# A change to a kernel

A Trainium2 kernel in raw Bass. Each change is traced through the code before it is run; then its result is given, and at the end why.

## The reference

~~~python
import numpy as np
import jax
import jax.numpy as jnp
def _softmax(x, axis=-1):
    return jax.nn.softmax(x, axis=axis)
def _gelu(x):
    return jax.nn.gelu(x, approximate=True)
def _silu(x):
    return jax.nn.silu(x)
def _sigmoid(x):
    return jax.nn.sigmoid(x)
def _layernorm(x, axis=-1, eps=1e-05):
    m = jnp.mean(x, axis=axis, keepdims=True)
    v = jnp.var(x, axis=axis, keepdims=True)
    return (x - m) / jnp.sqrt(v + eps)
def _scatter_add(tgt, idx, src, axis=0):
    return tgt.at[idx].add(src)
def _segment_sum(src, seg, n):
    return jax.ops.segment_sum(src, seg, n)
kernel_name = 'mk_gnn_ffn_d1_gnn_r8_dd4e93'
def setup_inputs(seed: int=0):
    np.random.seed(seed)
    _w = jnp.asarray
    def _rec_inputs():
        import jax
        import jax.numpy as jnp
        _gk = jax.random.key(seed)
        x = -0.0003713 + 1 * jax.random.normal(jax.random.fold_in(_gk, 1), (6250, 256), jnp.float32)
        src = jax.random.randint(jax.random.fold_in(_gk, 2), (100000,), 0, 6250, jnp.int32)
        dst = jax.random.randint(jax.random.fold_in(_gk, 3), (100000,), 0, 6250, jnp.int32)
        _o = jnp.argsort(dst, stable=True)
        src = src[_o]
        dst = dst[_o]
        edge_weight = jax.random.uniform(jax.random.fold_in(_gk, 12), (100000,), jnp.float32, 0.0, 0.999999)
        return (x, src, dst, edge_weight)
    x, src, dst, edge_weight = _rec_inputs()
    def _L0_gnn_setup():
        import jax, jax.numpy as jnp
        import numpy as np
        N = 6250
        D = 256
        E = 200000
        BN_EPS = 1e-05
        def gcn_conv(x, src, dst, w, W, b, n):
            xw = x @ W
            deg = jax.ops.segment_sum(w, dst, num_segments=n)
            dinv = jnp.where(deg > 0, jax.lax.rsqrt(deg), 0.0)
            norm = dinv[src] * w * dinv[dst]
            out = jax.ops.segment_sum(xw[src] * norm[:, None], dst, num_segments=n)
            return out + b
        key = jax.random.key(seed)
        ks = jax.random.split(key, 9)
        x = jax.random.normal(ks[0], (N, D), dtype=jnp.float32)
        edge_index = jax.random.randint(ks[1], (2, E), 0, N, dtype=jnp.int64)
        edge_weight = jax.random.uniform(ks[2], (E,), dtype=jnp.float32)
        s = 1.0 / np.sqrt(D)
        W1 = jax.random.uniform(ks[3], (D, D), minval=-s, maxval=s, dtype=jnp.float32)
        b1 = jnp.zeros((D,), dtype=jnp.float32)
        W2 = jax.random.uniform(ks[4], (D, D), minval=-s, maxval=s, dtype=jnp.float32)
        b2 = jnp.zeros((D,), dtype=jnp.float32)
        gamma = jnp.ones((D,), dtype=jnp.float32)
        beta = jnp.zeros((D,), dtype=jnp.float32)
        return {'x': x, 'edge_index': edge_index, 'edge_weight': edge_weight, 'W1': W1, 'b1': b1, 'W2': W2, 'b2': b2, 'gamma': gamma, 'beta': beta}
    _L0_gnn_all = _L0_gnn_setup()
    _L0_gnn_in = {k: v for k, v in _L0_gnn_all.items() if k in ('W1', 'b1', 'W2', 'b2', 'gamma', 'beta')}
    del _L0_gnn_all
    def _L0_ffn_setup():
        import jax, jax.numpy as jnp
        import numpy as np
        B, T, D, H, E = (16, 512, 256, 512, 8)
        key = jax.random.key(seed)
        ks = jax.random.split(key, 5)
        x = jax.random.normal(ks[0], (B, T, D), dtype=jnp.float32)
        gate_w = jax.random.normal(ks[1], (D, E), dtype=jnp.float32) * 0.02
        gate_b = jnp.zeros((E,), dtype=jnp.float32)
        W1 = jax.random.normal(ks[2], (E, D, H), dtype=jnp.float32) * 0.02
        b1 = jnp.zeros((E, H), dtype=jnp.float32)
        W2 = jax.random.normal(ks[3], (E, H, D), dtype=jnp.float32) * 0.02
        b2 = jnp.zeros((E, D), dtype=jnp.float32)
        return {'x': x, 'gate_w': gate_w, 'gate_b': gate_b, 'W1': W1, 'b1': b1, 'W2': W2, 'b2': b2}
    _L0_ffn_all = _L0_ffn_setup()
    _L0_ffn_in = {k: v for k, v in _L0_ffn_all.items() if k in ('gate_w', 'gate_b', 'W1', 'b1', 'W2', 'b2')}
    del _L0_ffn_all
    return {'x': x, 'src': src, 'dst': dst, 'edge_weight': edge_weight, 'L0_gnn_W1': _L0_gnn_in['W1'], 'L0_gnn_b1': _L0_gnn_in['b1'], 'L0_gnn_W2': _L0_gnn_in['W2'], 'L0_gnn_b2': _L0_gnn_in['b2'], 'L0_gnn_gamma': _L0_gnn_in['gamma'], 'L0_gnn_beta': _L0_gnn_in['beta'], 'L0_ffn_gate_w': _L0_ffn_in['gate_w'], 'L0_ffn_gate_b': _L0_ffn_in['gate_b'], 'L0_ffn_W1': _L0_ffn_in['W1'], 'L0_ffn_b1': _L0_ffn_in['b1'], 'L0_ffn_W2': _L0_ffn_in['W2'], 'L0_ffn_b2': _L0_ffn_in['b2']}
def reference(x, src, dst, edge_weight, L0_gnn_W1, L0_gnn_b1, L0_gnn_W2, L0_gnn_b2, L0_gnn_gamma, L0_gnn_beta, L0_ffn_gate_w, L0_ffn_gate_b, L0_ffn_W1, L0_ffn_b1, L0_ffn_W2, L0_ffn_b2):
    import jax
    import jax.numpy as jnp
    def _L0_gnn_ref(x, edge_index, edge_weight, W1, b1, W2, b2, gamma, beta):
        import jax, jax.numpy as jnp
        import numpy as np
        N = 6250
        D = 256
        E = 200000
        BN_EPS = 1e-05
        def gcn_conv(x, src, dst, w, W, b, n):
            xw = x @ W
            deg = jax.ops.segment_sum(w, dst, num_segments=n)
            dinv = jnp.where(deg > 0, jax.lax.rsqrt(deg), 0.0)
            norm = dinv[src] * w * dinv[dst]
            out = jax.ops.segment_sum(xw[src] * norm[:, None], dst, num_segments=n)
            return out + b
        n = x.shape[0]
        loop = jnp.arange(n, dtype=edge_index.dtype)
        src = jnp.concatenate([edge_index[0], loop])
        dst = jnp.concatenate([edge_index[1], loop])
        w = jnp.concatenate([edge_weight, jnp.ones((n,), dtype=edge_weight.dtype)])
        identity = x
        out = gcn_conv(x, src, dst, w, W1, b1, n)
        out = jax.nn.relu(out)
        out = gcn_conv(out, src, dst, w, W2, b2, n)
        mean = out.mean(axis=0)
        var = out.var(axis=0)
        out = (out - mean) * jax.lax.rsqrt(var + BN_EPS) * gamma + beta
        out = out + identity
        return jax.nn.relu(out)
    def _L0_ffn_ref(x, gate_w, gate_b, W1, b1, W2, b2):
        import jax, jax.numpy as jnp
        import numpy as np
        B, T, D, H, E = (16, 512, 256, 512, 8)
        Bb, Tt, Dd = x.shape
        Ee = gate_w.shape[1]
        xf = x.reshape(-1, Dd)
        N = xf.shape[0]
        logits = xf @ gate_w + gate_b
        probs = jax.nn.softmax(logits, axis=-1)
        top2_vals, top2_idx = jax.lax.top_k(probs, 2)
        cw = jnp.zeros((N, Ee), dtype=xf.dtype).at[jnp.arange(N)[:, None], top2_idx].add(top2_vals)
        def step(acc, params):
            w1, bb1, w2, bb2, we = params
            h = jax.nn.gelu(xf @ w1 + bb1, approximate=False)
            y = h @ w2 + bb2
            return (acc + we[:, None] * y, None)
        out, _ = jax.lax.scan(step, jnp.zeros_like(xf), (W1, b1, W2, b2, cw.T))
        return out.reshape(Bb, Tt, Dd)
    edge_index = jnp.stack([src, dst])
    x = x + _L0_gnn_ref(_layernorm(x, axis=-1), edge_index, edge_weight, L0_gnn_W1, L0_gnn_b1, L0_gnn_W2, L0_gnn_b2, L0_gnn_gamma, L0_gnn_beta)
    x = x + _L0_ffn_ref(_layernorm(x, axis=-1)[None], L0_ffn_gate_w, L0_ffn_gate_b, L0_ffn_W1, L0_ffn_b1, L0_ffn_W2, L0_ffn_b2)[0]
    return x
_drawn_inputs = setup_inputs
def setup_inputs(seed=0):
    import zlib
    import numpy as np
    out = dict(_drawn_inputs(seed))
    spreads = {'L0_gnn_b1': (0.0, 0.1),
     'L0_gnn_b2': (0.0, 0.8),
     'L0_gnn_gamma': (1.0, 0.2),
     'L0_gnn_beta': (0.0, 0.1),
     'L0_ffn_gate_b': (0.0, 0.739),
     'L0_ffn_b1': (0.0, 0.8),
     'L0_ffn_b2': (0.0, 0.538)}
    factors = {'L0_ffn_gate_w': 3.429, 'L0_ffn_W1': 4.916, 'L0_ffn_W2': 4.621}
    for name, (base, spread) in spreads.items():
        noise = np.random.default_rng([zlib.crc32(name.encode()), seed]).standard_normal(out[name].shape)
        drawn = base * np.exp(spread * noise) if base else spread * noise
        out[name] = jnp.asarray(drawn.astype(out[name].dtype))
    for name, factor in factors.items():
        out[name] = (out[name] * factor).astype(out[name].dtype)
    return out
~~~

## The kernel

This version passes the check below. Parts that the changes do not touch are left out, as marked.

~~~python
from contextlib import ExitStack, contextmanager
import concourse.bass as bass
from concourse import mybir
# ... lines 4 to 9 stand in the diff
P = 128
CH = 7
GT = 14
OH = 8
WIN = 448
# ... lines 15 to 18 left out
RW = 256
# ... lines 20 to 22 left out
KEY = 8192
ASLOTS = 7
# ... lines 25 to 32 stand in the diff
    def __init__(self, eng, sem):
        self.eng, self.sem, self.n, self.steps = eng, sem, 0, 0
# ... lines 35 to 39 left out
    def loop(self, count, steps):
        base, before = self.n, self.steps
        with self.eng.Fori(0, count) as i:
            self.n = i * steps + base
            yield i
            assert self.steps - before == steps, (self.steps - before, steps)
        self.n = base + steps * count
def gnn_ffn(nc, x, src, dst, edge_weight, g_W1, g_b1, g_W2, g_b2, g_gamma, g_beta,
            gate_w, gate_b, e_W1, e_b1, e_W2, e_b2, out):
    N, D = x.shape
    E = src.shape[0]
    NX, _, H = e_W1.shape
    KC = D // P
    HC = H // P
    NT = -(-N // P)
    TAIL = N - (NT - 1) * P
    NP = NT * P
    NCH = NT // CH
    ET = -(-E // (P * 2 * GT)) * 2 * GT
    NG = ET // GT
    RB = -(-(ET + 2 * GT) // P)
    EC = RB * P
# ... lines 62 to 64 left out
    NW = NP // WIN
    FT = (2 * N + NX * (P - 1)) // P
    assert NT == NCH * CH and NP == NW * WIN and EFULL == RB - 1 and ET % (2 * OH) == 0 and KC == 2
    DT = DG * GT
    DR = DT * P // RW
# ... lines 70 to 74 left out
    RH = HALO + RW + HALO
# ... lines 76 to 78 left out
    assert all(lo < hi and lo % 2 == 0 for lo, hi in BLOCKS) and NB * STEP <= EC
    assert DR * RW == DT * P and DR <= P and UNITS % ASLOTS == 0
# ... lines 81 to 87 stand in the diff
        def sem(name):
            return ctx.enter_context(nc.semaphore(name))
# ... lines 90 to 95 stand in the diff
        src_rowf, dst_rowf = edge_row[3], edge_row[4]
        dst_lo, dst_hi, dint = edge_row[5], edge_row[6], edge_row[7].bitcast(I32)
        at = 2 * GT * D
        G = arena[:, 0:at]
        S = arena[:, at:at + 2 * GT * P]
# ... lines 101 to 121 left out
        at = 0
        def early(cols, dt=F32):
# ... lines 124 to 142 left out
        in_block = early(DT)
        assert at <= KC * NP
# ... lines 145 to 157 stand in the diff
        pad_a, pad_b = [a[:, 0:PAD] for a in padded]
# ... lines 159 to 174 stand in the diff
        xsT, hT, yb, ys = late(2 * D), late(2 * H), late(2 * D), late(4 * D)
        gate_i = late(FT, I32)
        assert max(at, end) <= KC * NP
        edge_cols = sb("edge_cols", 4 * EC)
        srcT = edge_cols[:, 0:EC].bitcast(I32)
        dstT, wT, dst_rel = [edge_cols[:, n * EC:(n + 1) * EC] for n in (1, 2, 3)]
# ... lines 181 to 186 left out
        gstg = sb("gstg", 2, I32)
        iota = sb("iota", WIN)
        offs = sb("offs", NW)
        dcol = sb("dcol", NW)
# ... lines 191 to 198 stand in the diff
        gw = sb("gw", KC * NX)
        b1g, b2g, gam, bet = [sb(n, D) for n in ("b1g", "b2g", "gam", "bet")]
        gb = sb("gb", NX)
        b2e = sb("b2e", NX * D)
        b1e = sb("b1e", NX * HC)
        deg, dinv, mask, rstd, nmr, sc, nb = [sb(n, NT) for n in ("deg", "dinv", "mask", "rstd", "nmr", "sc", "nb")]
        ln = sb("ln", 2 * D)
        mean_b, scale_b = sb("mean_b", D), sb("scale_b", D)
# ... lines 207 to 215 left out
        cap, capx, endx = sb("cap", NX), sb("capx", NX), sb("endx", NX)
        cap_i = sb("cap_i", NX, I32)
# ... lines 218 to 223 stand in the diff
        def bank(b, cols, n=1):
            return psum[:, b:b + n, :].rearrange("p b f -> p (b f)")[:, 0:cols]
        key_p, iota_p, w_p = bank(7, RH), bank(7, RH + P)[:, RH:RH + P], bank(3, RH)
        ld_edges, ld_const, ld_exp = sem("ld_edges"), sem("ld_const"), sem("ld_exp")
        ld_x = [sem(f"ld_x{n}") for n in range(NCH)]
# ... lines 229 to 234 left out
        b1_turned = sem("b1_turned")
# ... lines 236 to 250 left out
        s_ready, summed, added, agg_done = sem("s_ready"), sem("summed"), sem("added"), sem("agg_done")
        gen_staged, gen_turn, gen_gathered = sem("gen_staged"), sem("gen_turn"), sem("gen_gathered")
        sem_gen_chain, fast_chain = sem("gen_chain"), sem("fast_chain")
        gen_s, gen_summed, gen_added = sem("gen_s"), sem("gen_summed"), sem("gen_added")
        lin_done, lin_used = sem("lin_done"), sem("lin_used")
        src_ready = sem("src_ready")
# ... lines 257 to 272 stand in the diff
        added_out = [sem(f"added_out{n}") for n in range(4)]
        xs_in = [sem(f"xs_in{n}") for n in range(XSLOTS // 2)]
# ... lines 275 to 322 left out
        SLOT_CH = [(NCH + 1) // 2, NCH // 2]
# ... lines 324 to 341 left out
        def slot(n):
            return ring[:, n * D:(n + 1) * D]
        def turned(j):
            return bank((0, 1, 3, 4, 5, 6, 7)[j], D)
# ... lines 346 to 352 stand in the diff
        def tile3(ap, n=CH):
            return ap.rearrange("p (t d) -> p t d", t=n)
        with nc.Block() as block:
            @block.sync
            def _(sp):
# ... lines 358 to 368 left out
                for a, r in ((src, src_h), (dst, dst_h)):
                    rows = a[0:(DR + 1) * RW].rearrange("(p e) -> p e", e=RW)
# ... lines 371 to 436 left out
                for c in range(NCH):
                    sp.wait_ge(lb_used, c + 1)
                    if c < NCH - 1:
                        sp.dma_start(rows_of(out, c), tile3(X[:, c * CH * D:(c + 1) * CH * D])).then_inc(total_set, 16)
                    else:
# ... lines 442 to 452 stand in the diff
                        sp.wait_ge(h_done, n - 3)
                    sp.dma_start(w1s[:, n % 4 * KC * H:(n % 4 + 1) * KC * H].rearrange("p (c h) -> p c h", c=KC),
                                 e_W1[bass.ds(e, 1), :, :].rearrange("e (c p) h -> p (e c) h", p=P)).then_inc(w1_in[n % 4], 16)
                sp.wait_ge(b1_turned, 2)
# ... lines 457 to 460 left out
                for u in range(4):
                    sp.wait_ge(added_out[u], 16 * len(range(u, FT, 4)) + 16)
            @block.gpsimd
            def _(pool):
                chain = Chain(pool, pool_chain)
                g = nc.gpsimd
# ... lines 467 to 474 stand in the diff
                g.memset(every, 1.0)
# ... lines 476 to 483 left out
                g.iota(spare_at, [[P, DT]], base=0, channel_multiplier=1,
                       allow_small_or_imprecise_dtypes=True).then_inc(cells_at, 1)
# ... lines 486 to 493 left out
                general = pool.value_load(flag_i[0:1, 0:1], min_val=0, max_val=1)
# ... lines 495 to 505 left out
                for layer in range(2):
                    for n in range(2):
                        pool.wait_ge(y_stored[n], stored(n, layer))
                    with pool.If(general == 0):
                        for k in range(GG):
# ... lines 511 to 514 left out
                            for j in range(GT):
                                n, t = k % 2 * GT + j, (DG + k) * GT + j
                                pool.indirect_dma_start(
                                    G[:, n * D:(n + 1) * D], None, y_tab[layer],
                                    bass.IndirectOffsetOnAxis(srcT[:, t:t + 1], 0)).then_inc(gathered[n // 2], 16)
                    with pool.Else():
                        with pool.Fori(0, ET) as i:
                            pool.wait_ge(gen_staged, i + (ET * layer + 1))
                            take_turn(gen_turn, i + (ET * layer + 1))
                            pool.indirect_dma_start(
# ... lines 525 to 559 stand in the diff
                    u = n % XSLOTS
                    if n >= XSLOTS:
                        pool.wait_ge(f_turned, n - XSLOTS + 1)
                        pool.wait_ge(row_weights, (n - XSLOTS) * 3 + 2)
                    pool.indirect_dma_start(xs[:, u * DX:(u + 1) * DX], None, rows_x,
                                            bass.IndirectOffsetOnAxis(slot_i[:, n:n + 1], 0)).then_inc(xs_in[u // 2], 16)
# ... lines 566 to 591 left out
            def _(act):
# ... lines 593 to 684 left out
                for c in range(NCH):
# ... lines 686 to 690 left out
                    for q in range(c * CH, (c + 1) * CH):
                        if q >= 12:
                            act.wait_ge(squared, q - 11)
                        a.activation(squares[q % 12], X[:, q * D:(q + 1) * D], ACT.Square,
                                     accum_out=ssq[:, q:q + 1]).then_inc(squared, 1)
                act.wait_ge(var_set, 4)
                a.activation(rstd[:, :], rstd[:, :], ACT.Sqrt).then_inc(sd_set, 1)
                act.wait_ge(lmax_set, 1)
# ... lines 699 to 722 stand in the diff
                    if not isinstance(j, int) or j >= 1:
                        act.wait_ge(o_done, j)
                    for c in range(HC):
                        ins = a.activation(hT[:, slot * H + c * P:slot * H + (c + 1) * P],
# ... lines 727 to 734 stand in the diff
                    if not isinstance(j, int):
                        act.wait_ge(added_out[y], (j - y) * 4 + 16)
                    elif j >= 4:
# ... lines 738 to 743 stand in the diff
            @block.vector
            def _(dve):
                chain, gen_chain, chain_fast = [Chain(dve, x) for x in (dve_chain, sem_gen_chain, fast_chain)]
# ... lines 747 to 996 left out
                def finish_rest(layer, first, chain):
                    for i in range(first, NT):
                        if layer == 1 and i == 1:
                            set_shift(chain)
                        finish(layer, i)
                    if layer == 0:
                        for i in range(NT - TURN_LAG, NT):
                            take_self(1, i, FINISH[0][0][i], 6)
                    else:
                        add_square(NT - 1)
                def aggregate(layer):
                    if layer == 0:
                        for n in range(SETS):
                            dve.wait_ge(self_turned, min(4 * n + 4, NT))
                            for t in range(4 * n, min(4 * n + 4, NT), 2):
                                m = min(2, NT - t)
                                v.tensor_copy(acc[:, :, t * P:(t + m) * P].rearrange("p c (t n) -> p c t n", n=P),
# ... lines 1014 to 1020 stand in the diff
                                v.tensor_scalar(S[:, n * P:(n + 1) * P], iota[:, 0:P], dst_rel[:, t:t + 1],
                                                wT[:, t:t + 1], ALU.is_equal, ALU.mult).then_inc(s_ready, 1)
# ... lines 1023 to 1058 left out
                                finish(layer, i)
                            add_group(k)
# ... lines 1061 to 1080 stand in the diff
                chain(v.tensor_scalar(mean_b[:, :], bank(6, D), 1.0 / N, None, ALU.mult))
                chain(v.tensor_tensor(scale_b[:, :], mean_b[:, :], mean_b[:, :], ALU.mult))
# ... lines 1083 to 1090 left out
                v.tensor_tensor(bet[:, :], bet[:, :], mean_b[:, :], ALU.subtract).then_inc(bn_set, 1)
                for c in range(NCH):
# ... lines 1093 to 1104 stand in the diff
                    xc = X[:, c * CH * D:(c + 1) * CH * D]
                    v.scalar_tensor_tensor(out=xc, in0=ring[:, n0:n0 + CH * D], scalar=0.0, in1=xc,
                                           op0=ALU.max, op1=ALU.add).then_inc(lb_used, 1)
# ... lines 1108 to 1113 left out
                def tt(o, i0, i1, op):
                    chain(v.tensor_tensor(o, i0, i1, op))
                for j in range(CH):
                    q = (NCH - 1) * CH + j
# ... lines 1118 to 1123 stand in the diff
                chain(v.tensor_copy(nmr[:, :], gated[:, :, NX]))
                tt(mask[:, :], nmr[:, :], nmr[:, :], ALU.mult)
                chain(v.scalar_tensor_tensor(out=rstd[:, :], in0=ssq[:, :], scalar=1.0 / D, in1=mask[:, :],
                                             op0=ALU.mult, op1=ALU.subtract))
                v.tensor_scalar(rstd[:, :], rstd[:, :], 0.0, LN_EPS, ALU.max, ALU.add).then_inc(var_set, 1)
# ... lines 1129 to 1141 stand in the diff
                v.tensor_scalar(by_choice[:, :, 1], red[:, :], -1.0, float(NX), ALU.mult, ALU.add)
                tt(by_tile(sel1), by_tile(sA), per_tile(red), ALU.is_equal)
# ... lines 1144 to 1191 left out
                chain(v.tensor_scalar(sel1[:, 0:2 * NT].bitcast(I32), pos_i, P - 1, None, ALU.bitwise_and))
                chain(v.tensor_scalar(sel2[:, 0:2 * NT].bitcast(I32), pos_i, P.bit_length() - 1, None,
# ... lines 1194 to 1199 stand in the diff
                        dve.wait_ge(hot_used, c - HOTS + 1)
                    rows, at, node = hot_parts(c)
                    by_slot = iota7.rearrange("p (n t) -> p n t", t=CH)
                    v.tensor_tensor(at, by_slot[:, 0:FT], pos_hi[:, rows].unsqueeze(1).broadcast_to([P, FT, CH]),
                                    ALU.is_equal).then_inc(hot_at, 1)
# ... lines 1205 to 1218 stand in the diff
                chain(v.tensor_scalar(sB[:, 1:FT], sB[:, 1:FT], 16.0, None, ALU.mult))
                v.tensor_copy(gate_i[:, 1:FT], sB[:, 1:FT]).then_inc(slots_set, 1)
                def expert_of(j):
                    return dve.value_load(texp_i[0:1, bass.ds(j, 1)], min_val=0, max_val=NX - 1)
                def take_in(j, u):
                    static = isinstance(j, int)
# ... lines 1225 to 1237 left out
                def ffn_step(j, u):
                    static = isinstance(j, int)
# ... lines 1240 to 1251 left out
            def _(pe):
# ... lines 1253 to 1480 left out
                m.matmul(bank(3, 8), ident[:, :], zeros[:, 0:8], start=True, stop=True).then_inc(logit_done, 1)
# ... lines 1482 to 1505 stand in the diff
                    ins.then_inc(f_turned, 1)
                def hidden(j, s, s4):
                    pe.wait_ge(w1_in[s4], j // 4 * 16 + 16 if isinstance(j, int) else (j - s4) * 4 + 16)
# ... lines 1509 to 1515 left out
                def output(j, s, e):
                    pe.wait_ge(h_act, j + 1)
                    for c in range(HC):
# ... lines 1519 to 1534 stand in the diff
                        pe.wait_ge(yb_ready, j - 1)
# ... lines 1536 to 1557 left out
~~~

## The check

Each version is built for the chip and then run in the instruction-level simulator with its race detector on. The run must end, and the outputs must be finite and agree with the reference within bounds. A version can fail by a data race, a semaphore race, a deadlock, NaN or inf, wrong values, a read of memory that it has not written, or a refusal by the build. The simulator fills memory that was never written with NaN and refuses most reads of bytes that still belong to an earlier tile. The race detector takes semaphore waits and drains, with what follows from them, as order. Queue order serves between TensorE's matmuls and transposes, except in the row-tile case below; on another engine it does not order a compute instruction's write after an earlier compute instruction's read, whatever the distance. It also counts as data races, when nothing orders them, two engines on one PSUM bank and 32-partition quadrant, reads included; two matmuls from different row tiles of one tiling mode into one bank and quadrant; and two Pool instructions in which different Q7 cores both read or both write the same 16 partitions, the cores being counted from each operand's start partition. A wait on an engine's compute instruction covers its earlier compute instructions. Most reads of SBUF or PSUM bytes last written under another tensor's name are refused, padding included.

## Change 1, to the kernel above

~~~diff
--- before.py
+++ after.py
@@ -4,6 +4,7 @@
 F32 = mybir.dt.float32
 I32 = mybir.dt.int32
 BF16 = mybir.dt.bfloat16
+F16 = mybir.dt.float16
 ALU = mybir.AluOpType
 ACT = mybir.ActivationFunctionType
 AX_X = mybir.AxisListType.X
@@ -25,8 +26,8 @@
 XSLOTS = 8
 XLEAD = 6
 SLACK = 80
-SCALED = 3
 HOTS = 3
+PART = 2
 LN_EPS = 1e-05
 BN_EPS = 1e-05
 class Chain:
@@ -81,7 +82,7 @@
     assert CELLS + DT * P < 2 ** 24 and MAXIN % 8 == 0 and MAXIN < HALO
     pairs = nc.dram_tensor("pair_weights", (CELLS + DT * P, 1), F32, kind="Internal").ap()
     y_tab = [nc.dram_tensor(f"conv{n}_rows", (NP, D), F32, kind="Internal").ap() for n in range(2)]
-    rows_x = nc.dram_tensor("rows_for_experts", (NP + P, D + 4), F32, kind="Internal").ap()
+    rows_x = nc.dram_tensor("rows_for_experts", (NP + P, D + 6), F32, kind="Internal").ap()
     with ExitStack() as ctx:
         def sb(name, cols, dt=F32):
             return ctx.enter_context(nc.sbuf_tensor(name, [P, cols], dt))
@@ -90,6 +91,7 @@
         X = sb("X", NT * D)
         ACC = sb("ACC", KC * NP)
         arena = sb("arena", NX * (KC * H + HC * D))
+        tmp = sb("tmp", 2 * D)
         acc = ACC[:, :].rearrange("p (c n) -> p c n", c=KC)
         edge_row = [arena[:, n * EC:(n + 1) * EC] for n in range(8)]
         src_row, dst_row, w_row = edge_row[0].bitcast(I32), edge_row[1].bitcast(I32), edge_row[2]
@@ -145,13 +147,14 @@
         at = 0
         def late(cols, dt=F32):
             nonlocal at
-            n = -(-cols // 2) if dt == BF16 else cols
+            n = -(-cols // 2) if dt in (BF16, F16) else cols
             at += n
             a = ACC[:, at - n:at]
             return a if dt == F32 else a.bitcast(dt)[:, 0:cols]
-        DX = D + 4
+        DX = D + 6
         T8 = NT * NX
-        XN = late(2 * CH * DX)
+        PARTS = -(-NCH // PART)
+        assert P * PART * CH <= 2 ** 11 and PARTS * FT <= 512
         PAD = 32 * NX
         prob, sel1, sel2, expd = [late(T8) for _ in range(4)]
         padded = [late(PAD + T8) for _ in range(2)]
@@ -159,16 +162,17 @@
         sA, sB = [a[:, PAD:PAD + T8] for a in padded]
         ends = [late(2 * NX) for _ in range(2)]
         member = prob[:, 0:-(-T8 // 2)].bitcast(BF16)[:, 0:T8]
-        pos, texp_f, texp_i, tile_past = late(2 * NT), late(FT), late(FT, I32), late(FT)
-        choice = late(4 * NT)
-        tile_b = late(2 * NT, BF16)
+        pos, texp_f, texp_i, tile_past = late(2 * NT), late(FT), late(FT, I32), late(FT * (NX - 1))
+        choice = late(6 * NT)
+        node_at = tmp[:, CH * P // 2:CH * P // 2 + NT].bitcast(F16)
+        by_part = padded[1][:, 0:PARTS * FT]
         pos_i = prob[:, 0:2 * NT].bitcast(I32)
         pos_lo, pos_hi = [prob[:, n * NT:(n + 1) * NT].bitcast(BF16) for n in (2, 3)]
         slot_i = prob[:, 4 * NT:4 * NT + FT].bitcast(I32)
         ffn_at = at
-        hot_lo = [late(CH * P, BF16) for _ in range(HOTS)]
-        hot_hi = [late(CH * FT, BF16) for _ in range(HOTS)]
-        hot_node = [late(CH * 2 * FT, BF16) for _ in range(HOTS)]
+        hot_lo = [late(CH * P, F16) for _ in range(HOTS)]
+        hot_hi = [late(CH * FT, F16) for _ in range(HOTS)]
+        hot_node = [late(CH * FT, F16) for _ in range(HOTS)]
         end = at
         at = ffn_at
         xs = late(XSLOTS * DX)
@@ -191,8 +195,7 @@
         ident, ones, not_pad = [sb(n, P) for n in ("ident", "ones", "not_pad")]
         zeros = sb("zeros", D)
         turns = sb("turns", 4)
-        tmp = sb("tmp", 2 * D)
-        rank8, place, spare = sb("rank8", NX), sb("place", 1), sb("spare", 1)
+        rank8, spare = sb("rank8", NX), sb("spare", 1)
         iota7 = tmp[:, 0:CH * P // 2].bitcast(BF16)
         tile_at = sb("tile_at", FT)
         W1g, W2g = sb("W1g", KC * D), sb("W2g", KC * D)
@@ -218,6 +221,7 @@
         wab, wcol = sb("wab", 4), sb("wcol", 4)
         dscr = sb("dscr", 1)
         NC = NX + 1
+        node_f = sb("node_f", 2 * NT)
         gate_mean = sb("gate_mean", KC * NC)
         squares = [G[:, 4 * KC * H + n * D:4 * KC * H + (n + 1) * D] for n in range(12)]
         psum = ctx.enter_context(nc.psum_tensor("psum", [P, 8, 512], F32))
@@ -257,16 +261,16 @@
         z_added, pads_cut = sem("z_added"), sem("pads_cut")
         sum_done, sq_ready, sq_used = sem("sum_done"), sem("sq_ready"), sem("sq_used")
         first_mean, shift_set, bn_set = sem("first_mean"), sem("shift_set"), sem("bn_set")
-        ln_ready, lb_ready, lb_used = [sem(n) for n in ("ln_ready", "lb_ready", "lb_used")]
+        ln_ready, lb_used = [sem(n) for n in ("ln_ready", "lb_used")]
         squared = sem("squared")
         n_turned, n_copied, logit_done = [sem(n) for n in ("n_turned", "n_copied", "logit_done")]
         lmax_set, exp_done = sem("lmax_set"), sem("exp_done")
         member_set, rank_done = sem("member_set"), sem("rank_done")
-        xn_ready, choice_set, choice_in = sem("xn_ready"), sem("choice_set"), sem("choice_in")
-        xn_stored = [sem(f"xn_stored{n}") for n in range(2)]
+        choice_set = sem("choice_set")
+        x_stored, choice_stored, x_normed = sem("x_stored"), sem("choice_stored"), sem("x_normed")
         total_set, iota7_set = sem("total_set"), sem("iota7_set")
         hot_ready, hot_used, slots_done = sem("hot_ready"), sem("hot_used"), sem("slots_done")
-        hot_at, hot_place, hot_tile = sem("hot_at"), sem("hot_place"), sem("hot_tile")
+        hot_at, hot_set = sem("hot_at"), sem("hot_set")
         slots_set, row_weights, yb_ready = [
             sem(n) for n in ("slots_set", "row_weights", "yb_ready")]
         may_add = sem("may_add")
@@ -346,7 +350,7 @@
         def hot_parts(c):
             rows = slice(c * CH, (c + 1) * CH)
             at = hot_hi[c % HOTS].rearrange("p (n t) -> p n t", t=CH)
-            node = hot_node[c % HOTS].rearrange("p (k n t) -> p k n t", t=CH, k=2)
+            node = hot_node[c % HOTS].rearrange("p (n t) -> p n t", t=CH)
             return rows, at, node
         def rows_of(table, c, tiles=CH):
             return table[bass.ds(c * (CH * P), tiles * P), :].rearrange("(t p) d -> p t d", p=P)
@@ -442,11 +446,10 @@
                         t0 = (NT - 1) * D
                         sp.dma_start(rows_of(out, c, CH - 1), tile3(X[:, c * CH * D:t0], CH - 1)).then_inc(total_set, 16)
                         sp.dma_start(out[(NT - 1) * P:N, :], X[0:TAIL, t0:t0 + D]).then_inc(total_set, 16)
-                for c in range(NCH):
-                    sp.wait_ge(xn_ready, CH * (c + 1))
-                    sp.wait_ge(choice_in, c + 1)
-                    r0 = (c % 2) * CH * DX
-                    sp.dma_start(rows_of(rows_x, c), tile3(XN[:, r0:r0 + CH * DX])).then_inc(xn_stored[c % 2], 16)
+                    sp.dma_start(rows_of(rows_x, c)[:, :, 0:D], tile3(X[:, c * CH * D:(c + 1) * CH * D])).then_inc(x_stored, 16)
+                sp.wait_ge(choice_set, 1)
+                sp.dma_start(rows_x[0:NP, D:DX].rearrange("(t p) k -> p t k", p=P),
+                             choice.rearrange("p (t k) -> p t k", k=6)).then_inc(choice_stored, 16)
                 def first_weights(n):
                     e = sp.value_load(texp_i[0:1, n:n + 1], min_val=0, max_val=NX - 1)
                     if n >= 4:
@@ -467,8 +470,7 @@
                 g.iota(iota[:, :], [[1, WIN]], base=0, channel_multiplier=0, allow_small_or_imprecise_dtypes=True)
                 g.iota(offs[:, :], [[-WIN, NW]], base=0, channel_multiplier=0, allow_small_or_imprecise_dtypes=True)
                 g.iota(rank8[:, :], [[-1, NX]], base=NX, channel_multiplier=0, allow_small_or_imprecise_dtypes=True)
-                g.iota(place[:, :], [[0, 1]], base=0, channel_multiplier=1, allow_small_or_imprecise_dtypes=True)
-                g.iota(spare[:, :], [[0, 1]], base=NP + P, channel_multiplier=1, allow_small_or_imprecise_dtypes=True)
+                g.iota(spare[:, :], [[0, 1]], base=NP + 1, channel_multiplier=1, allow_small_or_imprecise_dtypes=True)
                 g.iota(tile_at[:, :], [[P, FT]], base=0, channel_multiplier=0, allow_small_or_imprecise_dtypes=True)
                 g.memset(ident[:, :], 0.0)
                 g.memset(below, -1.0)
@@ -525,35 +527,19 @@
                                 G[:, 0:D], None, y_tab[layer],
                                 bass.IndirectOffsetOnAxis(gstg[:, 0:1], 0)).then_inc(gen_gathered, 16)
                 pool.wait_ge(bn_set, 1)
-                for c in range(NCH):
-                    for t in range(c * CH, c * CH + SCALED if c else 0):
-                        rows = acc[:, :, t * P:(t + 1) * P]
-                        g.tensor_tensor(rows, rows, scale_b[:, :].rearrange("p (c n) -> p c n", c=KC),
-                                        ALU.mult).then_inc(lb_ready, 1)
-                    for j in range(CH):
-                        pool.wait_ge(ln_ready, c * CH + j + 1)
-                        a = slot(c % 2 * CH + j)
-                        g.tensor_tensor(a, a, bet[:, :], ALU.add).then_inc(lb_ready, 1)
-                pool.wait_ge(logit_done, 1)
                 g.iota(iota7.rearrange("p (n t) -> p n t", t=CH), [[1, P], [0, CH]], base=0, channel_multiplier=0,
                        allow_small_or_imprecise_dtypes=True)
-                g.iota(tile_b.rearrange("p (k t) -> p k t", k=2), [[0, 2], [1, NT]], base=1, channel_multiplier=0,
-                       allow_small_or_imprecise_dtypes=True).then_inc(iota7_set, 1)
-                pool.wait_ge(choice_set, 1)
-                for c in range(NCH):
-                    if c >= 2:
-                        pool.wait_ge(xn_stored[c % 2], 16 * (c // 2))
-                    g.tensor_copy(tile3(XN[:, (c % 2) * CH * DX:(c % 2 + 1) * CH * DX])[:, :, D:DX],
-                                  choice[:, 4 * CH * c:4 * CH * (c + 1)].rearrange("p (t k) -> p t k", k=4)
-                                  ).then_inc(choice_in, 1)
-                pool.wait_ge(choice_set, 2)
-                chain(g.tensor_scalar(texp_f[:, :], tile_at[:, :], endx[:, 0:1], None, ALU.is_ge))
-                for e in range(1, NX - 1):
-                    chain(g.tensor_scalar(tile_past[:, :], tile_at[:, :], endx[:, e:e + 1], None, ALU.is_ge))
-                    chain(g.tensor_tensor(texp_f[:, :], texp_f[:, :], tile_past[:, :], ALU.add))
-                g.tensor_copy(texp_i[:, :], texp_f[:, :]).then_inc(b1_turned, 1)
-                for n in range(2):
-                    pool.wait_ge(xn_stored[n], 16 * SLOT_CH[n])
+                both = node_f[:, :].rearrange("p (k t) -> p k t", k=2)
+                whole = NT // (PART * CH) * PART * CH
+                for half in range(2):
+                    g.iota(both[:, half, 0:whole].rearrange("p (s t) -> p s t", t=PART * CH),
+                           [[0, whole // (PART * CH)], [P, PART * CH]], base=1, channel_multiplier=1,
+                           allow_small_or_imprecise_dtypes=True)
+                chain(g.iota(both[:, :, whole:NT], [[0, 2], [P, NT - whole]], base=1, channel_multiplier=1,
+                             allow_small_or_imprecise_dtypes=True))
+                g.tensor_copy(node_at, node_f[:, :]).then_inc(iota7_set, 1)
+                pool.wait_ge(x_stored, 16 * NCH)
+                pool.wait_ge(choice_stored, 16)
                 pool.wait_ge(spare_zeroed, 32)
                 pool.wait_ge(total_set, 16 * (NCH + 1))
                 def gather(n):
@@ -699,24 +685,8 @@
                 a.activation(expd[:, :], prob[:, :], ACT.Exp).then_inc(exp_done, 1)
                 act.wait_ge(lmax_set, 2)
                 a.activation(second_exp[:, :], cw2[:, :], ACT.Exp).then_inc(exp_done, 1)
-                def expert_rows(c):
-                    if c >= 2:
-                        act.wait_ge(xn_stored[c % 2], 16 * (c // 2))
-                    for j in range(CH):
-                        n, t = (c % 2) * CH + j, CH * c + j
-                        a.activation(XN[:, n * DX:n * DX + D], X[:, t * D:(t + 1) * D], ACT.Identity,
-                                     bias=nmr[:, t:t + 1], scale=rstd[:, t:t + 1]).then_inc(xn_ready, 1)
-                def places(c):
-                    _, at, node = hot_parts(c)
-                    act.wait_ge(hot_at, c + 1)
-                    a.activation(node[:, 0], at, ACT.Copy,
-                                 scale=place[:, 0:1]).then_inc(hot_place, 1)
-                for c in range(NCH - 2):
-                    expert_rows(c)
-                for c in range(2 * NCH):
-                    places(c)
-                    if c in (2, 5):
-                        expert_rows(NCH - 2 + c // 3)
+                act.wait_ge(squared, NT)
+                a.activation(squares[0][:, 0:1], zeros[:, 0:1], ACT.Gelu)
                 def gelu(j, slot):
                     e = act.value_load(texp_i[0:1, bass.ds(j, 1)], min_val=0, max_val=NX - 1)
                     act.wait_ge(h_done, j + 1)
@@ -727,8 +697,19 @@
                                            psum[:, 2 + slot, c * P:(c + 1) * P], ACT.Gelu,
                                            bias=b1e[:, bass.ds(e * HC + c, 1)])
                     ins.then_inc(h_act, 1)
+                def norm_rows(n, u, turn_of_pair):
+                    if u % 2 == 0:
+                        act.wait_ge(xs_in[u // 2], turn_of_pair)
+                    row = xs[:, u * DX:(u + 1) * DX]
+                    a.activation(row[:, 0:D], row[:, 0:D], ACT.Identity, bias=row[:, D + 5:D + 6],
+                                 scale=row[:, D + 4:D + 5]).then_inc(x_normed, 1)
                 def ffn_step(j, u):
-                    if not isinstance(j, int) or j + 1 < FT:
+                    static = isinstance(j, int)
+                    if not static or j + 3 < FT:
+                        into = (u + 3) % XSLOTS
+                        norm_rows(j + 3, into, (j + 3) // XSLOTS * 32 + 16 * min(2, FT - j - 3) if static else
+                                  (j - u) * (32 // XSLOTS) + 32 * ((u + 3) // XSLOTS + 1))
+                    if not static or j + 1 < FT:
                         gelu(j + 1, (u + 1) % 2)
                     act.wait_ge(yb_ready, j + 1)
                     y = u % 4
@@ -738,6 +719,8 @@
                         act.wait_ge(added_out[y], j // 4 * 16 + 16)
                     a.activation(ys[:, y * D:(y + 1) * D], yb[:, (u % 2) * D:(u % 2 + 1) * D], ACT.Copy,
                                  scale=wcol[:, y:y + 1]).then_inc(ys_ready, 1)
+                for n in range(3):
+                    norm_rows(n, n, 32)
                 act.wait_ge(b1_turned, 2)
                 gelu(0, 0)
                 by_eights(act, ffn_step)
@@ -1014,7 +997,21 @@
                                               bank(t // 2 % 6, m * D).rearrange("p (t c n) -> p c t n", c=KC, n=P)
                                               ).then_inc(self_added, m)
                     dve.wait_ge(self_added, NT * (layer + 1))
-                    with dve.If(general == 0):
+                    with dve.If(general == 1):
+                        with gen_chain.loop(ET, 1) as i:
+                            v.tensor_copy(gstg[:, 0:1], srcT[:, bass.ds(i, 1)]).then_inc(gen_staged, 1)
+                            gen_chain(v.tensor_scalar(dcol[:, :], offs[:, :], dstT[:, bass.ds(i, 1)], None, ALU.add))
+                            for w in range(NW):
+                                v.tensor_scalar(S[:, 0:WIN], iota[:, :], dcol[:, w:w + 1], wT[:, bass.ds(i, 1)],
+                                                ALU.is_equal, ALU.mult).then_inc(gen_s, 1)
+                                dve.wait_ge(gen_summed, i * NW + (ET * NW * layer + w + 1))
+                                dve.wait_ge(gen_added, i * NW + (ET * NW * layer + w + 1))
+                                a = acc[:, :, w * WIN:(w + 1) * WIN]
+                                v.tensor_tensor(a, a, psum[:, 0:2, 0:WIN], ALU.add).then_inc(gen_added, 1)
+                        dve.wait_ge(gen_added, 1 + ET * NW * (layer + 1))
+                        v.memset(dscr[:, :], 0.0).then_inc(agg_done, 1)
+                        finish_rest(layer, 0, gen_chain)
+                    with dve.Else():
                         def build(k):
                             for j in range(GT):
                                 n, t = k % 2 * GT + j, (DG + k) * GT + j
@@ -1061,20 +1058,6 @@
                         dve.wait_ge(added, GG * (layer + 1))
                         v.memset(dscr[:, :], 0.0).then_inc(agg_done, 1)
                         finish_rest(layer, NT - len(FINISH[layer][2]), chain_fast)
-                    with dve.Else():
-                        with gen_chain.loop(ET, 1) as i:
-                            v.tensor_copy(gstg[:, 0:1], srcT[:, bass.ds(i, 1)]).then_inc(gen_staged, 1)
-                            gen_chain(v.tensor_scalar(dcol[:, :], offs[:, :], dstT[:, bass.ds(i, 1)], None, ALU.add))
-                            for w in range(NW):
-                                v.tensor_scalar(S[:, 0:WIN], iota[:, :], dcol[:, w:w + 1], wT[:, bass.ds(i, 1)],
-                                                ALU.is_equal, ALU.mult).then_inc(gen_s, 1)
-                                dve.wait_ge(gen_summed, i * NW + (ET * NW * layer + w + 1))
-                                dve.wait_ge(gen_added, i * NW + (ET * NW * layer + w + 1))
-                                a = acc[:, :, w * WIN:(w + 1) * WIN]
-                                v.tensor_tensor(a, a, psum[:, 0:2, 0:WIN], ALU.add).then_inc(gen_added, 1)
-                        dve.wait_ge(gen_added, 1 + ET * NW * (layer + 1))
-                        v.memset(dscr[:, :], 0.0).then_inc(agg_done, 1)
-                        finish_rest(layer, 0, gen_chain)
                 aggregate(0)
                 aggregate(1)
                 dve.wait_ge(sum_done, 2)
@@ -1093,12 +1076,11 @@
                     n0 = c % 2 * CH * D
                     l3 = tile3(ring[:, n0:n0 + CH * D])
                     conv = [acc[:, k, c * CH * P:(c + 1) * CH * P].rearrange("p (t n) -> p t n", n=P) for k in range(KC)]
-                    own = SCALED if c else 0
                     for k in range(KC):
-                        ins = v.tensor_tensor(conv[k][:, own:], conv[k][:, own:], scale_b[:, k * P:(k + 1) * P].unsqueeze(1).broadcast_to(
-                            [P, CH - own, P]), ALU.mult)
-                    chain(ins)
-                    dve.wait_ge(lb_ready, CH * (c + 1) + SCALED * c)
+                        v.tensor_tensor(conv[k], conv[k], scale_b[:, k * P:(k + 1) * P].unsqueeze(1).broadcast_to([P, CH, P]), ALU.mult)
+                    dve.wait_ge(bn_set, 1)
+                    dve.wait_ge(ln_ready, CH * (c + 1))
+                    chain(v.tensor_tensor(l3, l3, bet[:, :].unsqueeze(1).broadcast_to([P, CH, D]), ALU.add))
                     for k in range(KC):
                         ins = v.tensor_tensor(l3[:, :, k * P:(k + 1) * P], l3[:, :, k * P:(k + 1) * P], conv[k], ALU.add)
                     chain(ins)
@@ -1118,6 +1100,7 @@
                     dve.wait_ge(n_turned, q + 1)
                     v.tensor_copy(acc[:, :, q * P:(q + 1) * P], turned(j).rearrange("p (c n) -> p c n", c=KC)
                                   ).then_inc(n_copied, 1)
+                by_choice = choice.rearrange("p (t k) -> p t k", k=6)
                 dve.wait_ge(squared, NT)
                 dve.wait_ge(logit_done, 1)
                 gated = bank(2, NT * NC).rearrange("p (t e) -> p t e", e=NC)
@@ -1129,13 +1112,13 @@
                 dve.wait_ge(sd_set, 4)
                 chain(v.reciprocal(mask[:, :], rstd[:, :]))
                 tt(by_tile(prob), gated[:, :, 0:NX], per_tile(mask), ALU.mult)
-                v.tensor_copy(rstd[:, :], mask[:, :])
-                v.scalar_tensor_tensor(out=nmr[:, :], in0=nmr[:, :], scalar=-1.0, in1=mask[:, :], op0=ALU.mult, op1=ALU.mult)
+                v.tensor_copy(by_choice[:, :, 4], mask[:, :])
+                v.scalar_tensor_tensor(out=by_choice[:, :, 5], in0=nmr[:, :], scalar=-1.0, in1=mask[:, :],
+                                       op0=ALU.mult, op1=ALU.mult)
                 tt(by_tile(prob), by_tile(prob), per_expert(gb), ALU.add)
                 chain(v.tensor_reduce(red[:, :], by_tile(prob), AX_X, ALU.max))
                 v.tensor_tensor(by_tile(prob), by_tile(prob), per_tile(red), ALU.subtract).then_inc(lmax_set, 1)
                 dve.wait_ge(lmax_set, 1)
-                by_choice = choice.rearrange("p (t k) -> p t k", k=4)
                 chain(v.scalar_tensor_tensor(out=by_tile(sA), in0=by_tile(prob), scalar=0.0, in1=per_expert(rank8),
                                              op0=ALU.is_equal, op1=ALU.mult))
                 chain(v.tensor_reduce(red[:, :], by_tile(sA), AX_X, ALU.max))
@@ -1194,6 +1177,11 @@
                                       ALU.logical_shift_right))
                 v.tensor_copy(pos_hi, sel2[:, 0:2 * NT].bitcast(I32))
                 chain(v.tensor_copy(pos_lo, sel1[:, 0:2 * NT].bitcast(I32)))
+                past = tile_past.rearrange("p (n e) -> p n e", e=NX - 1)
+                tt(past, tile_at[:, :].unsqueeze(2).broadcast_to([P, FT, NX - 1]),
+                   endx[:, 0:NX - 1].unsqueeze(1).broadcast_to([P, FT, NX - 1]), ALU.is_ge)
+                chain(v.tensor_reduce(texp_f[:, :], past, AX_X, ALU.add))
+                v.tensor_copy(texp_i[:, :], texp_f[:, :]).then_inc(b1_turned, 1)
                 dve.wait_ge(iota7_set, 1)
                 for c in range(2 * NCH):
                     if c >= HOTS:
@@ -1205,14 +1193,21 @@
                     v.tensor_tensor(hot_lo[c % HOTS].rearrange("p (n t) -> p n t", t=CH), by_slot,
                                     pos_lo[:, rows].unsqueeze(1).broadcast_to([P, P, CH]), ALU.is_equal).then_inc(hot_ready, 1)
                     dve.wait_ge(hot_at, c + 1)
-                    v.tensor_tensor(node[:, 1], at, tile_b[:, rows].unsqueeze(1).broadcast_to([P, FT, CH]),
-                                    ALU.mult).then_inc(hot_tile, 1)
+                    v.tensor_tensor(node, at, node_at[:, rows].unsqueeze(1).broadcast_to([P, FT, CH]),
+                                    ALU.mult).then_inc(hot_set, 1)
+                part_at = wab[:, 0:PARTS]
+                chain(v.tensor_scalar(part_at, iota[:, 0:PARTS], float(P * PART * CH), None, ALU.mult))
                 dve.wait_ge(slots_done, 1)
-                node_lo, node_hi = [bank(5, 2 * FT)[:, k * FT:(k + 1) * FT] for k in range(2)]
-                v.tensor_scalar(sA[:, 0:FT], node_hi, 0.5, spare[:, 0:1], ALU.is_lt, ALU.mult)
-                chain(v.tensor_scalar(sB[:, 0:FT], node_hi, float(P), float(-P), ALU.mult, ALU.add))
-                chain(v.tensor_tensor(sA[:, 0:FT], sA[:, 0:FT], node_lo, ALU.add))
-                chain(v.tensor_tensor(sel1[:, 0:FT], sA[:, 0:FT], sB[:, 0:FT], ALU.add))
+                found, sums_of = bank(5, PARTS * FT), by_part[:, :]
+                chain(v.scalar_tensor_tensor(out=sums_of.rearrange("p (s n) -> p s n", s=PARTS),
+                                             in0=found.rearrange("p (s n) -> p s n", s=PARTS), scalar=0.5,
+                                             in1=part_at.unsqueeze(2).broadcast_to([P, PARTS, FT]),
+                                             op0=ALU.is_gt, op1=ALU.mult))
+                chain(v.tensor_tensor(sums_of, sums_of, found, ALU.add))
+                chain(v.tensor_reduce(sA[:, 0:FT], sums_of.rearrange("p (s n) -> p n s", s=PARTS), AX_X, ALU.add))
+                chain(v.tensor_scalar(sB[:, 0:FT], sA[:, 0:FT], 0.5, spare[:, 0:1], ALU.is_lt, ALU.mult))
+                chain(v.scalar_tensor_tensor(out=sel1[:, 0:FT], in0=sA[:, 0:FT], scalar=-1.0, in1=sB[:, 0:FT],
+                                             op0=ALU.add, op1=ALU.add))
                 v.tensor_copy(slot_i, sel1[:, 0:FT]).then_inc(slots_set, 1)
                 dve.wait_ge(b1_turned, 2)
                 chain(v.tensor_tensor(sB[:, 1:FT], texp_f[:, 1:FT], texp_f[:, 0:FT - 1], ALU.not_equal))
@@ -1482,24 +1477,25 @@
                 pe.wait_ge(member_set, 1)
                 m.matmul(bank(4, T8), every, member, start=True, stop=True)
                 m.matmul(bank(3, T8), below, member, start=True, stop=True).then_inc(rank_done, 1)
+                m.matmul(bank(5, PARTS * FT), ident[:, :], zeros[:, 0:1].broadcast_to([P, PARTS * FT]),
+                         start=True, stop=False, skip_group_check=True)
                 for c in range(2 * NCH):
                     pe.wait_ge(hot_ready, c + 1)
-                    pe.wait_ge(hot_place, c + 1)
-                    pe.wait_ge(hot_tile, c + 1)
+                    pe.wait_ge(hot_set, c + 1)
                     lo = hot_lo[c % HOTS].rearrange("p (n t) -> p n t", t=CH)
                     _, _, node = hot_parts(c)
+                    part = c % NCH // PART
                     for j in range(CH):
-                        ins = m.matmul(bank(5, 2 * FT).rearrange("p (k n) -> p k n", k=2), lo[:, :, j], node[:, :, :, j], start=(c + j == 0),
-                                       stop=(c == 2 * NCH - 1 and j == CH - 1))
+                        ins = m.matmul(bank(5, PARTS * FT)[:, part * FT:(part + 1) * FT], lo[:, :, j], node[:, :, j],
+                                       start=False, stop=c == 2 * NCH - 1 and j == CH - 1, skip_group_check=True)
                     ins.then_inc(hot_used, 1)
                 m.matmul(bank(3, 8), ident[:, :], zeros[:, 0:8], start=True, stop=True).then_inc(slots_done, 1)
                 pe.wait_ge(b1_turned, 2)
                 pe.wait_ge(ld_exp, 16 * NX)
                 def expert_of(j):
                     return pe.value_load(texp_i[0:1, bass.ds(j, 1)], min_val=0, max_val=NX - 1)
-                def turn_x(j, u, turn_of_pair):
-                    if u % 2 == 0:
-                        pe.wait_ge(xs_in[u // 2], turn_of_pair)
+                def turn_x(j, u):
+                    pe.wait_ge(x_normed, j + 1)
                     for k in range(KC):
                         ins = m.transpose(bank(u % 2, D)[:, k * P:(k + 1) * P],
                                           xs[:, u * DX + k * P:u * DX + (k + 1) * P], ident[:, :])
@@ -1519,16 +1515,14 @@
                         ins = m.matmul(bank(4 + s, D), hT[:, s * H + c * P:s * H + (c + 1) * P],
                                        w2e[:, bass.ds(e * (HC * D) + c * D, D)], start=(c == 0), stop=(c == HC - 1))
                     ins.then_inc(o_done, 1)
-                turn_x(0, 0, 32)
-                turn_x(1, 1, 32)
+                turn_x(0, 0)
+                turn_x(1, 1)
                 hidden(0, 0, 0)
                 def ffn_step(j, u):
                     static = isinstance(j, int)
                     e = expert_of(j)
                     if not static or j + 2 < FT:
-                        into = (u + 2) % XSLOTS
-                        turn_x(j + 2, into, (j + 2) // XSLOTS * 32 + 16 * min(2, FT - j - 2) if static else
-                               (j - u) * (32 // XSLOTS) + 32 * ((u + 2) // XSLOTS + 1))
+                        turn_x(j + 2, (u + 2) % XSLOTS)
                     if not static or j + 1 < FT:
                         hidden(j + 1, (u + 1) % 2, (u + 1) % 4)
                     if not static or j >= 2:
~~~

### Trace

1. Hunks in order.
- `F16` added; `SCALED` goes, `PART = 2`.
- `rows_x` widens to D+6; `tmp` is allocated earlier.
- `late` handles F16; `XN` goes; `DX` = 262; `tile_past` and `choice` grow; `node_at` sits in `tmp`; `by_part` aliases `padded[1]`; hot buffers become F16.
- `place` goes; `node_f` is new.
- Semaphores: `x_stored`, `choice_stored`, `x_normed`, `hot_set` new; `lb_ready`, `xn_*`, `choice_in`, `hot_place`, `hot_tile` gone.
- `hot_parts` loses the k axis.
- SP stores raw `X` and `choice` into `rows_x`.
- Pool: `spare` base NP+1; scaling, `bet` add, choice copy and `texp` go; node iotas; new waits.
- ACT: `expert_rows`, `places` go; dummy Gelu; `norm_rows`.
- DVE: If/Else swapped; scaling and `bet` add; `by_choice` fields 4, 5; `texp`; slot decode from bank 5.
- PE: zeroing matmul on bank 5, per-part accumulation, `turn_x` waits on `x_normed`.

2. Constants. N = 6250, NT = 49, NP = 6272, NCH = 7, FT = (12500+1016)//128 = 105, PARTS = 4, T8 = 392. The assertion holds: 1792 ≤ 2048 and 420 ≤ 512. `by_part` needs 420 of PAD+T8 = 648 columns. `node_at` is `tmp[448:497]`, after `iota7` in `tmp[0:448]`, inside 512. `XN` (3640 columns) leaves while `tile_past` gains 630 and `choice` 98, so the `ACC` bound loosens.

3. The SP store of `X`. The new line `sp.dma_start(rows_of(rows_x, c)[:, :, 0:D], ...).then_inc(x_stored, 16)` has the indentation of the loop body, level with `if c < NCH - 1`, so it runs for c = 0..6 after `sp.wait_ge(lb_used, c + 1)`. The total is 7·16 = 112, and Pool waits `x_stored` for `16 * NCH` = 112, the full count. For `total_set`, 6·16 + 2·16 = 128 = 16·(NCH+1), unchanged. The store covers rows 0..6271, the same range ACT read before in `expert_rows`. Both counts agree.

4. `choice` store. SP waits `choice_set` ≥ 1, as Pool did. Fields 4 and 5 are written on DVE before the `tt` on `prob` and the `lmax_set` increment, which DVE itself waits on, so a later DVE increment covers them. Where `choice_set` is incremented is left out. Formerly Pool waited at 1 and at 2. Now value 2 is never waited on; SP waits at 1, the value used before, met by the first in-order DVE increment. The DMA makes 128·49 runs of 24 bytes, 392 per engine, far under the 65,535 limit. The spare rows' zeroing (`spare_zeroed`) is left out; whether it spans columns up to the new DX cannot be read.

5. Pool iotas. `iota7` formerly came after `pool.wait_ge(logit_done, 1)`; it now follows only `pool.wait_ge(bn_set, 1)`. Is `tmp` still used after `bn_set`? No printed line after `bn_set` names it; the earlier users are left out. `bn_set` covers all earlier DVE work. `whole` = 42; the iotas write `both[:, half, 0:42]` and `both[:, :, 42:49]`, disjoint. The `chain` on the last one covers the earlier ones before `g.tensor_copy(node_at, node_f)`. Values: 1 + p + 128·t', at most 1792, exact in F16. `iota7_set` then covers `iota7` too.

6. BN stage on DVE. `dve.wait_ge(bn_set, 1)` orders the read of `bet` and, from there, `scale_b` came earlier in left-out lines. `ln_ready` ≥ 7(c+1) orders `l3` after its producer: 7, 28, 49 for c = 0, 3, 6. The `chain` on the `bet` add covers both `conv[k]` multiplies before they are read. For c = 0 the scaling spans all tiles as before (`own` was 0). The Pool writes are fully replaced.

7. Aliasing after `XN` leaves. `late` buffers now start at `ACC` column 0: `prob` at 0:392, `sel1`, `sel2`, `expd` to 1568, `padded` to 2864. `acc` holds turned data until the gate matmuls end. DVE waits `logit_done` before writing `prob`, `choice`. Any early fill of `pad_a`, `pad_b` is in lines left out; those columns lay in `acc` before also (5208 up), so their writer already had to follow the last use of `acc`. `every` and `below` are not placed in printed lines.

8. `texp` on DVE. `tt(past, ...)` chains, the reduce chains, and the copy increments `b1_turned`. The sum over e = 0..6 of `tile_at >= endx[e]` equals the removed Pool loop. `endx` is written on DVE earlier and chained instructions sit between. `b1_turned` keeps two increments and every printed wait is for 2.

9. Bank 5 zeroing. The matmul follows the `rank_done` matmul on PE, which waited `member_set`, a DVE increment later than the copies out of `turned(4)` = bank 5. `start=True` with 128 output partitions clears the bank's bits and sets them over columns 0:420, as the Trainium skill's "PSUM — Partial Sum Buffer" describes, so the `start=False` matmuls add onto zero. Output is 420 columns, within one bank. The moving operand has step 0 in fp32; the Trainium skill does not say whether that is refused. Parts: c = 0, 1 → 0; c = 6 → 3; c = 7 → 0; c = 13 → 3, matching the iota's groups of 14 tiles. Both operands are F16.

10. Hot ring. `node` is written after `hot_at` ≥ c+1; reuse of slot c%3 waits `hot_used` ≥ c−2. ACT's removed read of `at` leaves only DVE's own read, covered because PE waited `hot_set` before `hot_used`. The DVE `is_equal` ops mix BF16 inputs with F16 outputs and compute in fp32.

11. Slot decode. `part_at = wab[:, 0:4]` gets 0, 1792, 3584, 5376, provided `iota` still holds 0.. and is unchanged. `by_part` covers `pad_b` and `sB[0:164]`; earlier DVE reads are covered by chains, and `sB[:, 0:FT]` is rewritten only after the chained reduce. Node at tile 48, partition 105: found = 1+105+128·6 = 874, plus 5376, minus 1 = 6249, correct. An empty slot gives NP+1+p−1 = NP+p, as the old NP+P+p−P did. Later `wab` writes follow chained waits past its read.

12. `norm_rows`. In place on `row[0:D]`, bias and scale at D+5, D+4. n = 0, 2 wait 32; n = 1 rides on n = 0's wait, and n = 3 on n = 2's. j = 5: into 0, 8//8·32+32 = 64. j = 101: tile 104, 13·32+16 = 432, for gathers 0, 1, ..., 104 on pair 0: 13·2+1 = 27 → 432. Slot reuse waits `f_turned`, which follows `x_normed`. DVE's `take_in` reads the choice fields in left-out lines, disjoint columns. Cycle test: `norm_rows(j+3)` may need gather j+4, XLEAD = 6 ahead; the Pool loop is left out, and PE already needed up to j+3. No printed cycle forms.

13. Dummy Gelu. It writes `squares[0][:, 0:1]` after `squared` ≥ 49, without an increment. `squares` begins at `G[4*KC*H]`, beyond four weight slots; a later writer there is not printed.

14. If/Else swap. `general` is 0 or 1, the branches keep their bodies, and each uses its own chain object, so trace order changes no count.

15. Weighing. No printed line shows a certain fault. The open points are the early `iota7` write into `tmp`, the step-0 matmul operand, spare-row width and the dummy Gelu. The riskiest printed access is the in-place `norm_rows` on `xs`, closed by `act.wait_ge(xs_in[u // 2], turn_of_pair)` and `pe.wait_ge(x_normed, j + 1)`. The forecast is a pass, with a data race the likeliest alternative.

Verdict before the run: it passes the check (chance of passing: 62 in 100).

### Result

The version passed the check.

## Why change 1 passed

A near version gave wrong values:

~~~text
output 0 (6250, 256): relative error 5.287e-01 (under 2e-2 is asked for); farthest at (5372, 154): 4.966021537780762 for 17.08230209350586
~~~

From that version to this one:

~~~diff
--- before.py
+++ after.py
@@ -1478,4 +1478,6 @@
                 m.matmul(bank(4, T8), every, member, start=True, stop=True)
                 m.matmul(bank(3, T8), below, member, start=True, stop=True).then_inc(rank_done, 1)
+                m.matmul(bank(5, PARTS * FT), ident[:, :], zeros[:, 0:1].broadcast_to([P, PARTS * FT]),
+                         start=True, stop=False, skip_group_check=True)
                 for c in range(2 * NCH):
                     pe.wait_ge(hot_ready, c + 1)
@@ -1484,8 +1486,7 @@
                     _, _, node = hot_parts(c)
                     part = c % NCH // PART
-                    first, last = c == part * PART, c == NCH + min((part + 1) * PART, NCH) - 1
                     for j in range(CH):
                         ins = m.matmul(bank(5, PARTS * FT)[:, part * FT:(part + 1) * FT], lo[:, :, j], node[:, :, j],
-                                       start=first and j == 0, stop=last and j == CH - 1, skip_group_check=True)
+                                       start=False, stop=c == 2 * NCH - 1 and j == CH - 1, skip_group_check=True)
                     ins.then_inc(hot_used, 1)
                 m.matmul(bank(3, 8), ident[:, :], zeros[:, 0:8], start=True, stop=True).then_inc(slots_done, 1)
~~~

The fragile place is bank 5, where four sums of 105 columns each (420 in all) stay open together. `part = c % NCH // PART` runs 0,0,1,1,2,2,3 for c = 0..6 and again for c = 7..13, so every part is revisited after the others have begun.

The rule comes from the Trainium skill, "PSUM — Partial Sum Buffer": a starting matmul clears the written-bits of the whole bank on the quadrants it writes, and a later matmul without the flag overwrites where a bit is clear.

The near version had `start=first and j == 0`, true at c = 0, 2, 4, 6. The starts at c = 2, 4 and 6 cleared the bits of parts 0, 1 and 2 in turn, so the first matmul of c = 7, 9 and 11 replaced the sums of the first pass. Those slots then likely decoded as empty and pointed at `spare` rows, which fits the finite error of 5.287e-01. The element quoted, row 5372, lies in tile 41, part 2, one of the wiped parts.

This version opens with one matmul of `ident` on `zeros[:, 0:1].broadcast_to([P, PARTS * FT])` with `start=True`, writing zeros and setting the bits over all 420 columns; every later matmul has `start=False` and adds. The chip was not run.

The trace in hindsight. Step 9 decided it: it tied the single `start=True` matmul to the written-bits and ran the part order for both passes. It did not state that per-part starts would wipe earlier parts, which the near version shows.

Steps 4, 5, 7, 12 and 13 rested partly on left-out lines: the `choice_set` increment, `spare_zeroed`, earlier users of `tmp`, the pad fill, the gather loop, later writers of `squares`. Step 11 assumed `iota` unchanged.

The pass settles, for the build and the simulator on these inputs, the step-0 fp32 moving operand, the earlier `iota7` write, the spare-row width and the dummy Gelu. The swapped `general == 1` branch was likely not run.

To carry over. When a change splits one PSUM accumulation into several column ranges of one bank that are visited in turn and revisited, list every matmul with `start=True` in issue order: only the first matmul issued in that bank and quadrant may carry it.
